# Two-layer graph network with layer norm, edge messages and softmax aggregation

A Trainium2 kernel in raw Bass, and a series of changes to it. Each change is traced through the code, then its result is given.

The kernel normalises 6250 node rows, applies a ReLU, stores the result as `table0`, and then walks the edges in 196 chunks of 1024. For each chunk GpSimd gathers source rows into one of the `RS` = 8 slots of `rows`, TensorE writes the edge product into `ea_ps`, VectorE adds the rows to it in `add_rows`, and `take_max` clamps the sum at zero into `msg`. TensorE sums the messages per destination window with one-hot matmuls, and VectorE adds the windows into `acc`, which feeds a two-matmul node update. The second layer forms softmax-weighted sums, either from count matrices or by gathering `table1`, as the flag `fast` chooses. Hand-written counting semaphores such as `rows_in`, `ea_done`, `add_done` and `msg_done` order the engines.

## The inputs

The reference program's inputs, by name, type and shape:

~~~text
x: float32 [6250, 96]
src: int32 [200000]
dst: int32 [200000]
edge_attr_96: float32 [200000, 96]
L0_gnn_W_edge: float32 [96, 96]
L0_gnn_b_edge: float32 [96]
L0_gnn_eps: float32 []
L0_gnn_W1: float32 [96, 96]
L0_gnn_b1: float32 [96]
L0_gnn_W2: float32 [96, 96]
L0_gnn_b2: float32 [96]
L1_gnn_W: float32 [96, 96]
L1_gnn_b: float32 [96]
~~~

## The kernel

This version passes the check below. Parts that the changes do not touch are left out, as marked.

~~~python
from contextlib import ExitStack
import math
import numpy as np
import concourse.bass as bass
from concourse import mybir
F32 = mybir.dt.float32
F16 = mybir.dt.float16
I16 = mybir.dt.int16
I32 = mybir.dt.int32
ALU = mybir.AluOpType
ACT = mybir.ActivationFunctionType
AX = mybir.AxisListType
P = 128
N = 6250
E = 200000
D = 96
NP = 125
NJ = N // NP
LN_EPS = 1e-5
MSG_EPS = 1e-7
T = 8
CE = T * P
T_END = -(-E // P) % T
NS = 4
RS = 8
IS = 16
NC = -(-E // (CE * NS)) * NS
HC = NC // 2
WIN = 128
WIN_LOG2 = 7
WN = 8
WC = WN * NJ
NB = -(-N // P)
BW = P // WN
BU = 6
FEAT = 5760
NE = 4
HIGH_ON_ACT = (2, 4)
NW2 = 2
NWIN = NB * BW
NPAD = NB * P - 1
NW = NPAD + 1 + WIN
MAXWIN = NW // WIN + 1
NT = NC * T
QT = -(-NT // P)
SC = 12
NSTEP = NC * SC
assert NSTEP > NT + NWIN - 1
GS = 3
GC = SC // GS
CB = 4
PW = 2
NPAIR = NWIN // PW
PB = CB // PW
OB = 4
SB = 392
assert NPAIR == SB and NPAIR % OB == 0
MW = 20
assert MW >= SC + GC + 2
MS = 5
LO_SCALE = 2048.0
P_SCALE = 0.25
COUNT_MAX = 2048.0
JG = 5
NG = NJ // JG
UC = 250
UP = UC // NJ
HB = 4
TH = T // 2
NU = 5
UN = NJ // NU
AU = 7
EVEN = NP // 16 * 16
def gnn_kernel(nc, x, src, dst, tile_src, tile_dst, edge_t, w_edge_t, b_edge, eps,
               w1_t, b1, w2_t, b2, wg, bg, out):
    table0 = nc.dram_tensor("table0", (N, D), F32, kind="Internal").ap()
    table1 = nc.dram_tensor("table1", (N, 2 * D), F32, kind="Internal").ap()
    residual = nc.dram_tensor("residual", (N, D), F32, kind="Internal").ap()
    counts = nc.dram_tensor("counts", (P, NWIN, WC), F16, kind="Internal").ap()
    with ExitStack() as ctx:
        def sb(name, shape, dt=F32):
            return ctx.enter_context(nc.sbuf_tensor(name, shape, dt))
        def sem(name):
            return ctx.enter_context(nc.semaphore(name))
        xs = sb("xs", [NP, NJ, D])
        features_buf = sb("features_buf", [P, NJ * D])
        hs = features_buf[0:NP, :].rearrange("p (j d) -> p j d", d=D)
        planes = sb("planes", [P, 2 * NW])
        acc = planes[0:D, :].rearrange("f (a n) -> f a n", a=2)
        zone = sb("zone", [P, NS * CE + SC * WC // 2])
        rows_buf = sb("rows_buf", [P, BW * WC])
        onehot = sb("onehot", [P, 2, T, WIN])
        onehot_x = sb("onehot_x", [P, T, WIN])
        index = sb("index", [P, IS, T], I32)
        dstf = sb("dstf", [P, NC * T])
        first_bc = sb("first_bc", [P, NC])
        rel_x = sb("rel_x", [P, T])
        win_step = sb("win_step", [P, MAXWIN])
        iota_w = sb("iota_w", [P, WIN])
        iota_c = sb("iota_c", [P, WC], I16)
        ident = sb("ident", [P, P])
        upper = sb("upper", [P, P])
        ones = sb("ones", [P, P])
        ones16 = sb("ones16", [P, P], F16)
        zeros = sb("zeros", [P, WC])
        iota_i = sb("iota_i", [P, P], I32)
        iota_d = sb("iota_d", [P, P], I32)
        iota_ti = sb("iota_ti", [P, QT], I32)
        iota_t = sb("iota_t", [P, QT])
        step_i = sb("step_i", [P, MAXWIN], I32)
        span = sb("span", [P, 2, NC])
        ends = sb("ends", [HC, 2, 2])
        dspan = sb("dspan", [HC, 2])
        ispan = sb("ispan", [HC, 2], I32)
        more_i = sb("more_i", [HC, 2], I32)
        more = sb("more", [HC, 2])
        diag = sb("diag", [HC, 2, HC])
        meta = sb("meta", [1, NC, MW], I32)
        tail = sb("tail", [1, NC + 1, 3], I32)
        ready = sb("ready", [1, NPAIR], I32)
        tstat = sb("tstat", [P, 3, QT])
        tstat_i = sb("tstat_i", [P, 3, QT], I32)
        tile_win = sb("tile_win", [P, 3, QT])
        disorder = sb("disorder", [P, QT])
        bad = sb("bad", [P, 4])
        good = sb("good", [P, 3])
        reach = sb("reach", [P, QT])
        last_win = sb("last_win", [P, QT])
        row_sum = sb("row_sum", [P, NPAIR])
        fast = sb("fast", [1, 1], I32)
        exp_bias = sb("exp_bias", [P, 1])
        wet = sb("wet", [P, D])
        w1s = sb("w1s", [D, D])
        w2s = sb("w2s", [D, D])
# ... lines 135 to 147 left out
        soft = sb("soft", [P, 2, 4, 2 * D])
        rows = rows_buf[:, 0:RS * T * D].rearrange("p (s t d) -> p s t d", s=RS, t=T)
        rows_x = rows_buf[:, 0:NS * T * 2 * D].rearrange("p (s t d) -> p s t d", s=NS, t=T)
        edges = zone[:, 0:NS * CE].rearrange("p (s e) -> p s e", s=NS)
        pair_hot = zone[:, NS * CE:].bitcast(F16).rearrange("p (s c) -> p s c", s=SC)
# ... lines 153 to 175 left out
        HJ = NJ // 2
# ... lines 177 to 183 left out
        ps = ctx.enter_context(nc.psum_tensor("ps", [P, 8, 512], F32))
# ... lines 185 to 188 left out
        x_in = [sem(f"x_in{u}") for u in range(NU)]
        filled = sem("filled")
        w_in = sem("w_in")
        dst_in = sem("dst_in")
# ... lines 193 to 210 left out
        bad_ready = sem("bad_ready")
        bad_ps = sem("bad_ps")
        most_ready = sem("most_ready")
        before_ps = sem("before_ps")
        tail_out = sem("tail_out")
        part_ready = sem("part_ready")
        part_cast = sem("part_cast")
        row_out = sem("row_out")
        mask_ready = sem("mask_ready")
        mask_used = sem("mask_used")
        tile_ps = sem("tile_ps")
        part_ps = sem("part_ps")
        ready_ps = sem("ready_ps")
        part_out = sem("part_out")
        epsp_ready = sem("epsp_ready")
        turned = sem("turned")
        turned_out = sem("turned_out")
        hidden_ps = sem("hidden_ps")
        hidden_out = sem("hidden_out")
        node_ps = sem("node_ps")
        node_out = sem("node_out")
        fast_ready = sem("fast_ready")
        update_ready = sem("update_ready")
        out_done = sem("out_done")
        vchain = sem("vchain")
        gathers_begun = sem("gathers_begun")
        iota_moved = sem("iota_moved")
        index_in = [sem(f"index_in{h}") for h in range(2)]
        edges_in = [sem(f"edges_in{h}") for h in range(2)]
        rows_in = [sem(f"rows_in{u}") for u in range(RS)]
        x_index = [sem(f"x_index{h}") for h in range(2)]
        x_rows = [sem(f"x_rows{u}") for u in range(NS)]
        ea_done = sem("ea_done")
        add_done = sem("add_done")
        msg_done = sem("msg_done")
        onehot_done = sem("onehot_done")
        sum_done = sem("sum_done")
        acc_done = sem("acc_done")
        layer_summed = sem("layer_summed")
        x_first = [sem(f"x_first{l}") for l in range(2)]
        x_onehot = [sem(f"x_onehot{l}") for l in range(2)]
        x_sum = [sem(f"x_sum{l}") for l in range(2)]
        x_acc = [sem(f"x_acc{l}") for l in range(2)]
        row_done = sem("row_done")
        pair_done = sem("pair_done")
        step_done = sem("step_done")
        moved = sem("moved")
        cleared = sem("cleared")
        first_clear = sem("first_clear")
        stored = [sem(f"stored{u}") for u in range(OB)]
        logit_ready = sem("logit_ready")
        exp_ready = sem("exp_ready")
        stage_ready = sem("stage_ready")
        stage_out = sem("stage_out")
        fexp_ready = sem("fexp_ready")
        exp_high = [sem(f"exp_high{k}") for k in range(2)]
        exp_low = sem("exp_low")
        weighted_ready = sem("weighted_ready")
# ... lines 269 to 284 left out
        def load(engine, row, lo, n, most):
            regs = [engine.alloc_register(engine_name(engine) + f"_reg{k}") for k in range(n)]
            engine.reg_load(regs, row[0:1, bass.ds(lo, n)])
            values = [engine.snap(r, min_val=0, max_val=m) for r, m in zip(regs, most)]
            for r in regs:
                engine.free_register(r)
            return values
        def at_least_zero(engine, value, most):
            reg = engine.alloc_register(engine_name(engine) + "_low")
            engine.reg_alu(reg, value, 0, ALU.max)
            bounded = engine.snap(reg, min_val=0, max_val=most)
            engine.free_register(reg)
            return bounded
        names = [0]
        def engine_name(engine):
            names[0] += 1
            return f"meta{names[0]}"
        flat_meta = meta[:, :, :].rearrange("a c m -> a (c m)")
        flat_tail = tail[:, :, :].rearrange("a c m -> a (c m)")
        def by_column(buf):
            return buf.rearrange("f (p j) -> f j p", j=NJ)
        def turned_group(dest, g):
            return [(by_column(dest)[:, g * JG + j0:g * JG + j0 + n, :],
                     ps[0:D, 2 * (g % 2) + b, 0:n * P].rearrange("f (j p) -> f j p", p=P)[:, :, 0:NP])
                    for b, j0, n in ((0, 0, 4), (1, 4, 1))]
        def fast_of(engine):
            engine.wait_ge(fast_ready, 1)
            return engine.value_load(fast[0:1, 0:1], min_val=0, max_val=1)
        def tile_groups(b):
            return range(max(0, b * SB - NWIN) // P, min(QT, (b * SB + SB - 1) // P + 1))
        def by_tile(buf, dt):
            return buf.bitcast(dt).rearrange("p (q e) -> p q e", q=QT)
        own_rows = table0
        def wait_high(engine, u):
            on_act = u in HIGH_ON_ACT
            engine.wait_ge(exp_high[on_act], sum((v in HIGH_ON_ACT) == on_act for v in range(u + 1)))
        t1 = table1.rearrange("(p j) d -> p j d", j=NJ)
        block = ctx.enter_context(nc.Block())
        @block.sync
        def _(sp):
            def load_index(c, half):
                u = half * (IS // 2)
                sp.dma_start(index[:, u:u + IS // 2, :].rearrange("p s t -> p (s t)"),
                             src[:, bass.ds(c * T, T * IS // 2)]).then_inc(index_in[half], 16)
            def load_edges(c, half):
                u = half * (NS // 2)
                sp.dma_start(edges[0:D, u:u + NS // 2, :].rearrange("f s e -> f (s e)"),
                             edge_t[:, bass.ds(c * CE, CE * NS // 2)]).then_inc(edges_in[half], 16)
            nodes = x.rearrange("(p j) d -> p j d", j=NJ)
            for u in range(NU):
# ... lines 335 to 350 left out
            def edges_after(c, half):
                sp.wait_ge(ea_done, c + 2)
                load_edges(c + NS, half)
            def index_after(c, half):
                sp.wait_ge(add_done, c + 2 * RS)
                load_index(c + IS, half)
            with sp.Fori(0, NC // IS - 1) as i:
                for u in range(0, IS, 2):
                    edges_after(i * IS + u, u // 2 % 2)
                    if u % RS == RS - 2:
                        index_after(i * IS + (u + 2 - RS), u // RS)
            for c in range(NC - IS - NS, NC - NS, 2):
                edges_after(c, c // 2 % 2)
                if c == NC - NS - IS + RS - 2:
                    index_after(c + 2 - RS, 0)
            with sp.If(fast_of(sp) > 0):
                def block_load(b):
                    sp.dma_start(blocks[b % 3], counts[:, b * BW:(b + 1) * BW, :].rearrange("p w c -> p (w c)")
                                 ).then_inc(block_in[b % 3], 16)
                def own_store(u):
                    sp.wait_ge(features, NU + u + 1)
                    for part in (slice(0, EVEN), slice(EVEN, NP)):
                        sp.dma_start(own_rows.rearrange("(p j) d -> p j d", j=NJ)[part, units[u], :],
                                     hs[part, units[u], :]).then_inc(own_out, 16)
# ... lines 375 to 389 left out
                for b in range(3, NB):
                    sp.wait_ge(block_ps, b)
                    block_load(b)
            with sp.Else():
                for half in range(2):
                    sp.wait_ge(stage_ready, half + 1)
                    sp.dma_start(t1[:, half * HJ:(half + 1) * HJ, :], stage).then_inc(stage_out, 16)
                sp.wait_ge(node_out, 2 * NG)
                sp.dma_start(out.rearrange("(p j) d -> p j d", j=NJ), xs[:, :, :]).then_inc(out_done, 16)
                sp.wait_ge(out_done, 16)
            sp.end_ifs()
        @block.gpsimd
        def _(pool):
            nc.gpsimd.iota(iota_d[:, :], pattern=[[1, P]], base=0, channel_multiplier=-1).then_inc(iota_ready, 1)
            nc.gpsimd.iota(iota_i[:, :], pattern=[[1, P]], base=0, channel_multiplier=0).then_inc(iota_ready, 1)
            nc.gpsimd.iota(iota_ti[:, :], pattern=[[P, QT]], base=0, channel_multiplier=1).then_inc(iota_ready, 1)
            nc.gpsimd.iota(step_i[:, :], pattern=[[WIN, MAXWIN]], base=WIN,
                           channel_multiplier=0).then_inc(iota_ready, 1)
            nc.gpsimd.memset(ones[:, :], 1.0).then_inc(filled, 1)
            nc.gpsimd.memset(ones16[:, :], 1.0).then_inc(filled, 1)
            nc.gpsimd.iota(iota_s, pattern=[[1, NSTEP]], base=0, channel_multiplier=0,
                           allow_small_or_imprecise_dtypes=True).then_inc(iota_ready, 1)
            nc.gpsimd.iota(iota_c[:, :], pattern=[[1, WC]], base=0, channel_multiplier=0,
                           allow_small_or_imprecise_dtypes=True).then_inc(iota_ready, 1)
            nc.gpsimd.memset(zeros[:, :], 0.0).then_inc(filled, 1)
            pool.wait_ge(filled, 3)
            pool.wait_ge(iota_ready, 6)
            nc.gpsimd.memset(node_t[D:P, :, :], 1.0).then_inc(filled, 1)
            pool.wait_ge(scaled, NU)
            nc.gpsimd.memset(zone[D:P, 0:NS * CE], 1.0).then_inc(filled, 1)
            def gather(into, table, at, signal, tiles=T):
                for t in range(tiles):
                    nc.gpsimd.indirect_dma_start(
                        out=into[:, t, :], out_offset=None, in_=table,
                        in_offset=bass.IndirectOffsetOnAxis(ap=at[:, t:t + 1], axis=0)).then_inc(signal, 16)
            def chunk_rows(i, u, tiles=T):
                pool.wait_ge(add_done, i * IS + (u + 1))
                if u % RS == 0:
                    pool.wait_ge(index_in[u // RS], (i + 1) * 16)
                pool.sem_inc(gathers_begun, 1)
                gather(rows[:, u % RS], table0, index[:, u], rows_in[u % RS], tiles)
            pool.wait_ge(table_out, 2 * NU * 16)
            with pool.Fori(0, NC // IS) as i:
                for u in range(IS):
                    chunk_rows(i, u)
            for u in range(NC % IS - 1):
                chunk_rows(NC // IS, u)
            chunk_rows(NC // IS, NC % IS - 1, T_END)
            with pool.If(fast_of(pool) < 1):
                pool.wait_ge(step_done, SC + NSTEP)
                nc.gpsimd.memset(zone[D:P, NS * CE:NB * P], 1.0).then_inc(ones_ready, 1)
                pool.wait_ge(stage_out, 32)
                with pool.Fori(0, NC // NS) as i:
                    for u in range(NS):
                        pool.wait_ge(sum_done, i * NS + (u + NC + 2))
                        pool.wait_ge(x_index[u // 2], (i + 1) * 16)
                        pool.sem_inc(gathers_begun, 1)
                        gather(rows_x[:, u], table1, index[:, u], x_rows[u])
            pool.end_ifs()
        @block.tensor
        def _(pe):
            pe.sem_inc(sum_done, NS)
            pe.sem_inc(step_done, SC)
            pe.sem_inc(mask_used, MS)
            pe.sem_inc(block_ps, 2)
            def transposes(layer):
                for g in range(NG):
                    pe.wait_ge(features, layer * NU + g * JG // UN + 1)
                    if layer == 0 and (g + 1) * JG % UN == 0:
                        pe.wait_ge(more_features, g * JG // UN + 1)
                    if g >= 2:
                        pe.wait_ge(turned_out, layer * NG + g - 1)
                    for k in range(JG):
                        last = nc.tensor.transpose(
                            ps[0:D, 2 * (g % 2) + k // 4, (k % 4) * P:(k % 4) * P + NP],
                            hs[:, g * JG + k, :], ident[0:NP, 0:NP])
                    last.then_inc(turned, 1)
            def sums(layer, u, into, hot, tiles=range(T)):
                values = (msg[:, u % 2], rows_x[:, u])[layer]
                for part in range(layer + 1):
                    for t in tiles:
                        last = nc.tensor.matmul(into[:, part * WIN:(part + 1) * WIN],
                                                values[:, t, part * D:(part + 1) * D],
                                                hot[:, t, :], start=(t == 0), stop=(t == T - 1))
                return last
            def more_sums(layer, u, more_of, before_of):
                with pe.If(more_of > 0):
                    with pe.Fori(0, more_of) as k:
                        pe.wait_ge(x_onehot[layer], before_of + k + 1)
                        sums(layer, u, sum_ps[u % 2], onehot_x[:, :, :]).then_inc(x_sum[layer], 1)
            def edge_linear(u, half):
                for t in range(half * TH, (half + 1) * TH):
                    last = nc.tensor.matmul(ea_ps[:, half, (t % TH) * D:(t % TH + 1) * D],
                                            edges[:, u, t * P:(t + 1) * P], wet[:, :], start=True, stop=True)
                return last
            def count_checks(g):
                if g == 0:
                    pe.wait_ge(bad_ready, 2)
                    nc.tensor.transpose(ps[0:1, 6, 0:P], bad[:, 2:3], ident[:, :]).then_inc(bad_ps, 1)
            def node_layer(ready, n_ready, inputs, weight, layer):
                pe.wait_ge(ready, n_ready)
                for g in range(NG):
                    if g >= 4:
                        pe.wait_ge(node_out, layer * NG + g - 3)
                    for k in range(JG):
                        last = nc.tensor.matmul(ps[0:NP, g % 4, k * D:(k + 1) * D],
                                                inputs[:, g * JG + k, :], weight[:, :],
                                                start=True, stop=True)
                    last.then_inc(node_ps, 1)
                    if layer == 0:
                        count_checks(g)
            pe.wait_ge(const_ready, 1)
            pe.wait_ge(filled, 4)
            pe.wait_ge(span_ready, 1)
            for q in range(2):
# ... lines 505 to 510 left out
            for half in range(2):
                nc.tensor.matmul(ps[0:1, 7, half * HC:(half + 1) * HC], ends[:, 0, half:half + 1],
                                 ident[0:HC, 0:HC], start=True, stop=True)
                nc.tensor.matmul(ps[0:1, 7, NC + half * HC:NC + (half + 1) * HC], more[:, half:half + 1],
                                 ident[0:HC, 0:HC], start=True, stop=True)
            nc.tensor.matmul(ps[0:1, 5, 0:HC], more[:, 0:1], upper[0:HC, 0:HC], start=True, stop=True)
            nc.tensor.matmul(ps[0:1, 5, HC:NC], more[:, 0:1], ones[0:HC, 0:HC], start=True, stop=False)
            nc.tensor.matmul(ps[0:1, 5, HC:NC], more[:, 1:2], upper[0:HC, 0:HC], start=False, stop=True)
            nc.tensor.matmul(ps[:, 4, 0:NC], ones[0:HC, :], diag[:, :, :].rearrange("p a b -> p (a b)"),
                             start=True, stop=True).then_inc(meta_ps, 1)
            pe.wait_ge(most_ready, 1)
            nc.tensor.matmul(ps[:, 6, P:P + QT], after, tstat[:, 1, :], start=True, stop=True)
            nc.tensor.matmul(ps[:, 6, 2 * P:2 * P + QT], corner, tstat[:, 1, :], start=True, stop=True
                             ).then_inc(before_ps, 1)
            pe.wait_ge(bad_ready, 1)
            nc.tensor.matmul(ps[:, 6, 0:1], ones[:, :], bad[:, 0:1], start=True, stop=True).then_inc(bad_ps, 1)
            pe.wait_ge(turned_out, NG)
            pe.wait_ge(tail_out, 5)
# ... lines 529 to 570 left out
            pe.wait_ge(edges_in[0], 16)
            pe.wait_ge(filled, 5)
            edge_linear(0, 0)
            edge_linear(0, 1).then_inc(ea_done, 1)
            pe.wait_ge(meta_ready, 1)
            def count_steps(c, u, g, banks, free):
                pe.wait_ge(pair_done, c * GC + (g + 1))
                pe.wait_ge(cleared, free)
                for k in range(GS):
                    nc.tensor.matmul(count_ps[:, bass.ds(banks[k], WC)], row_hot[:, u % 2, g * GS + k, :],
                                     pair_hot[:, g * GS + k, :], start=False, stop=False,
                                     skip_group_check=True).then_inc(step_done, 1)
            def steps_of(c):
                values = load(pe, flat_meta, c * MW, SC + GC + 2,
                              [(CB - 1) * 512] * SC + [NPAIR] * GC + [MAXWIN, NC * MAXWIN])
                free = [at_least_zero(pe, values[SC + g], NPAIR) for g in range(GC)]
                more_of, before_of = values[SC + GC:]
                return ([(values[g * GS:(g + 1) * GS], free[g]) for g in range(GC)],
                        [more_of, at_least_zero(pe, before_of, NC * MAXWIN)])
            def chunk(i, u, ends=False):
                c = i * NS + u
                v = (u + 1) % NS
# ... lines 593 to 595 left out
                pe.wait_ge(msg_done, c + 1)
                pe.wait_ge(edges_in[v // 2], (i + (1 if v else 2)) * 16)
                edge_linear(v, 0)
                count_steps(c, u, 1, *steps[1])
                edge_linear(v, 1).then_inc(ea_done, 1)
                pe.wait_ge(onehot_done, c + 1)
                pe.wait_ge(acc_done, c + 1)
# ... lines 603 to 629 left out
            for k in range(N // UC):
                if k >= HB:
                    pe.wait_ge(hidden_out, k - HB + 1)
                nc.tensor.matmul(ps[0:D, k % HB, 0:UC], w1s[:, :], acc[:, 0, k * UC:(k + 1) * UC],
                                 start=True, stop=True).then_inc(hidden_ps, 1)
                if k % HB == HB - 1 and k // HB < GC:
                    count_steps(NC - 1, NS - 1, k // HB, *last_steps[k // HB])
            node_layer(hidden_out, N // UC, uT.rearrange("f (j p) -> f j p", j=NJ), w2s, 0)
            with pe.If(fast_of(pe) > 0):
# ... lines 639 to 647 left out
                def turn(b, u):
                    pe.wait_ge(soft_done, b + 3)
                    pe.wait_ge(soft_added, b + 1)
                    nc.tensor.transpose(ps[0:D, 2 + u % 2, 0:P], soft[:, u % 2, 3, 0:D], ident[:, :]
                                        ).then_inc(soft_turned, 1)
                def finish(b, u):
                    pe.wait_ge(soft_added, b + 3)
                    pe.wait_ge(final_ready, b + 1)
                    nc.tensor.matmul(ps[:, 4 + u % 2, 0:D], node_t[0:D + 1, u % 2, :], wgs[:, :],
                                     start=True, stop=True).then_inc(final_ps, 1)
                for b in range(2):
                    pe.wait_ge(block_in[b], 16)
# ... lines 660 to 679 left out
            with pe.Else():
                pe.wait_ge(node_out, NG)
                transposes(1)
                with pe.Fori(0, NC // NS) as i:
                    for u in range(NS):
                        c = i * NS + u
                        more_of, before_of = load(pe, flat_tail, c * 3 + 3, 2, [MAXWIN, NC * MAXWIN])
                        before_of = at_least_zero(pe, before_of, NC * MAXWIN)
                        pe.wait_ge(x_rows[u], (i + 1) * (16 * T))
                        pe.wait_ge(onehot_done, c + (1 + NC))
                        pe.wait_ge(acc_done, c + (1 + NC))
# ... lines 691 to 696 left out
        def _(act):
# ... lines 698 to 700 left out
            def deviation_of(layer, u):
                act.wait_ge(variance, layer * NU + u + 1)
                nc.scalar.activation(deviations[:, units[u]], mean_var[:, units[u], 1], ACT.Sqrt,
                                     bias=ln_eps[0:NP, 0:1]).then_inc(deviation, 1)
            def feature(layer, u):
                act.wait_ge(scaled, layer * NU + u + 1)
                for j in range(u * UN, u * UN + (AU, UN)[layer]):
                    last = nc.scalar.activation(hs[:, j, :], xs[:, j, :], ACT.Relu, scale=inverse[:, j:j + 1],
                                                bias=shift[:, j:j + 1])
                last.then_inc(features, 1)
            def norm(layer, store):
                deviation_of(layer, 0)
                for u in range(1, NU):
                    deviation_of(layer, u)
                    feature(layer, u - 1)
                    store(u - 1)
                feature(layer, NU - 1)
                store(NU - 1)
            def table_store(u):
                act.wait_ge(features, u + 1)
                act.wait_ge(more_features, u + 1)
                for part in (slice(0, EVEN), slice(EVEN, NP)):
                    act.dma_start(table0.rearrange("(p j) d -> p j d", j=NJ)[part, units[u], :],
                                  hs[part, units[u], :]).then_inc(table_out, 16)
            def load_index(c, half):
                u = half * (NS // 2)
                act.dma_start(index[:, u:u + NS // 2, :].rearrange("p s t -> p (s t)"),
                              src[:, bass.ds(c * T, T * NS // 2)]).then_inc(x_index[half], 16)
            act.wait_ge(eps_ready, 1)
            nc.scalar.activation(ln_eps[:, 1:2], ln_eps[:, 0:1], ACT.Sqrt)
# ... lines 731 to 753 left out
            def close(p, k, needed):
# ... lines 755 to 757 left out
                nc.scalar.activation(count_out[:, k], bank, ACT.Copy,
                                     accum_out=row_sum[:, bass.ds(p, 1)]).then_inc(moved, 1)
                act.wait_ge(moved, p + 1)
                nc.scalar.activation(bank, zeros[:, :].rearrange("p (w c) -> p w c", w=1).to_broadcast([P, PW, WC]),
                                     ACT.Copy).then_inc(cleared, 1)
                act.dma_start(counts[:, bass.ds(p * PW, PW), :], count_out[:, k]).then_inc(stored[k], 16)
            act.wait_ge(table_out, 2 * NU * 16)
            act.wait_ge(filled, 5)
            act.wait_ge(first_clear, 1)
            act.wait_ge(meta_ready, 1)
# ... lines 768 to 789 left out
                def exp_high_of(u):
                    act.wait_ge(fexp_ready, u + 1)
                    nc.scalar.activation(table16[0:NP, units[u], 2 * D:3 * D], exps[:, u % NE], ACT.Copy,
                                         scale=1.0 / LO_SCALE).then_inc(exp_high[1], 1)
                def product_high(u):
                    act.wait_ge(weighted_ready, u + 1)
                    nc.scalar.activation(table16[0:NP, units[u], 0:D], products[:, u % NW2], ACT.Copy,
                                         scale=1.0 / LO_SCALE).then_inc(weighted_high, 1)
# ... lines 798 to 812 left out
                def rows_of(s):
                    n = min(P, N - s * P)
                    return n, slice(s * P, s * P + n)
                def residual_load(s):
                    n, rows_at = rows_of(s)
                    if s >= 2:
                        act.dma_start(own[0:n, s % BU, :], own_rows[rows_at, :]).then_inc(residual_in[s % BU], 16)
                    act.dma_start(final[0:n, s % BU, :], residual[rows_at, :]).then_inc(residual_in[s % BU], 16)
# ... lines 821 to 850 left out
        def _(dve):
            def chained(signal):
                steps = [0]
                def chain(ins):
                    steps[0] += 1
                    ins.then_inc(signal, 1)
                    dve.wait_ge(signal, steps[0])
                return chain
            chain = chained(vchain)
            def moments_of(layer, u):
                for j in range(u * UN, (u + 1) * UN):
                    last = nc.vector.bn_stats(out=moments[:, j, :], in_=xs[:, j, :])
                chain(last)
                for j in range(u * UN, (u + 1) * UN):
                    last = nc.vector.bn_aggr(out=mean_var[:, j, :], in_=moments[:, j, :])
                last.then_inc(variance, 1)
            def scale_of(layer, u):
                dve.wait_ge(deviation, layer * NU + u + 1)
                chain(nc.vector.reciprocal(inverse[:, units[u]], deviations[:, units[u]]))
                nc.vector.scalar_tensor_tensor(shift[:, units[u]], mean_var[:, units[u], 0], -1.0,
                                               inverse[:, units[u]], ALU.mult, ALU.mult).then_inc(scaled, 1)
            def features_of(u):
# ... lines 873 to 878 left out
                nc.vector.tensor_scalar(rest, rest, 0.0, None, ALU.max).then_inc(more_features, 1)
            def hot(into, n, columns, numbers=iota_w[:, :]):
                return nc.vector.tensor_tensor(
                    into, numbers.rearrange("p (a j) -> p a j", a=1).to_broadcast([P, n, P]),
                    columns.rearrange("p (k a) -> p k a", a=1).to_broadcast([P, n, P]), ALU.is_equal)
            def add_window(layer, sums_of, first):
                window = acc[:, 0:layer + 1, bass.ds(first, WIN)]
                return nc.vector.tensor_tensor(
                    window, window, sums_of[:, 0:(layer + 1) * WIN].rearrange("f (a w) -> f a w", w=WIN), ALU.add)
            def take_sums(layer, u, c, values):
# ... lines 889 to 893 left out
                with dve.If(n > 0):
                    with dve.Fori(0, n) as k:
# ... lines 896 to 902 left out
                        at = nc.s_assert_within(
                            first + (k + 1) * WIN, 0, NPAD,
                            skip_runtime_bounds_check_because="it is at most the chunk's last node")
                        add_window(layer, sum_ps[u % 2], at).then_inc(x_acc[layer], 1)
                        dve.wait_ge(x_acc[layer], before + k + 1)
            def add_node(layer, g):
                dve.wait_ge(node_ps, layer * NG + g + 1)
                part = xs[:, g * JG:(g + 1) * JG, :].rearrange("p j d -> p (j d)")
                nc.vector.tensor_tensor(part, part, ps[0:NP, g % 4, 0:JG * D], ALU.add).then_inc(node_out, 1)
# ... lines 912 to 1013 left out
            def tile_masks(b, done):
                for q in tile_groups(b):
                    done += 1
                    dve.wait_ge(mask_used, done)
                    nc.vector.tensor_scalar(masks[:, (done - 1) % MS, :], step_tile[:, b * SB:(b + 1) * SB],
                                            iota_t[:, q:q + 1], None, ALU.is_equal).then_inc(mask_ready, 1)
                return done
# ... lines 1021 to 1025 left out
                chain(nc.vector.tensor_tensor(neg_win, step_tile[:, these], iota_s[:, these], ALU.subtract))
                dve.wait_ge(part_ps, b + 1)
                bank = 3 * (b % 2)
                chain(nc.vector.scalar_tensor_tensor(step_pair[:, these], neg_win, float(WC), ps[:, bank + 1, 0:SB],
                                                     ALU.mult, ALU.add))
                nc.vector.scalar_tensor_tensor(step_pair[:, these], ps[:, bank, 0:SB], 512.0, step_pair[:, these],
                                               ALU.mult, ALU.add).then_inc(part_out, 1)
            step_win = step_tile[0:1, :].bitcast(I32)
            chain(nc.vector.tensor_tensor(step_win, iota_s[0:1, :], step_tile[0:1, :], ALU.subtract))
            pair_no = meta[:, :, SC:SC + GC]
            chain(nc.vector.tensor_scalar(pair_no, step_win.rearrange("a (c g s) -> a c g s", g=GC, s=GS)[:, :, :, GS - 1],
                                          PW.bit_length() - 1, None, ALU.logical_shift_right))
            nc.vector.tensor_scalar(pair_no, pair_no, 1, None, ALU.add)
            nc.vector.tensor_scalar(meta[:, :, 0:SC], step_win.rearrange("a (c s) -> a c s", s=SC), CB - 1, 9,
                                    ALU.bitwise_and, ALU.logical_shift_left).then_inc(meta_ready, 1)
            dve.wait_ge(turned_out, NG)
            dve.wait_ge(row_out, NSTEP // SB)
            for k in range(2):
                nc.vector.tensor_copy(iota_ps[k], iota_w[:, :]).then_inc(iota_moved, 1)
            dve.wait_ge(iota_moved, 2)
            dve.wait_ge(meta_ready, 1)
            dve.wait_ge(tail_out, 5)
            by_bank = ea_ps.rearrange("p a (b d) -> p a b d", d=D)
            def add_rows(i, u):
                dve.wait_ge(ea_done, i * IS + (u + 1))
                into = rows[:, u % RS].rearrange("p (a b) d -> p a b d", b=TH)
                rounds = i * (IS // RS) + (1 + u // RS)
                dve.wait_ge(rows_in[u % RS], rounds * (16 * T))
                nc.vector.tensor_tensor(by_bank, by_bank, into, ALU.add).then_inc(add_done, 1)
            def last_rows(c):
                ea = by_bank[:, 0, 0:T_END, :]
                dve.wait_ge(ea_done, c + 1)
                dve.wait_ge(rows_in[c % RS], (c // RS) * (16 * T) + 16 * T_END)
                nc.vector.tensor_tensor(ea, ea, rows[:, c % RS, 0:T_END, :], ALU.add).then_inc(add_done, 1)
                dve.wait_ge(add_done, c + RS + 1)
                nc.vector.tensor_scalar(msg[:, c % 2, 0:T_END, :], ea, 0.0, None, ALU.max).then_inc(msg_done, 1)
            def take_max(i, u):
                dve.wait_ge(add_done, i * IS + (u + RS + 1))
                dve.wait_ge(sum_done, i * IS + (u + 3))
                nc.vector.tensor_scalar(msg[:, u % 2].rearrange("p (a b) d -> p a b d", b=TH), by_bank,
                                        0.0, None, ALU.max).then_inc(msg_done, 1)
            def edge_hots(i, u):
                dve.wait_ge(sum_done, i * IS + (u + 3))
                hot(onehot[:, u % 2], T, dstf[:, bass.ds(i * (IS * T) + u * T, T)], iota_ps[u % 2]
                    ).then_inc(onehot_done, 1)
            def row_hots(i, u):
                hot(row_hot[:, u % 2], SC, step_row[:, bass.ds(i * (IS * SC) + u * SC, SC)], iota_ps[u % 2]
                    ).then_inc(row_done, 1)
            def pair_hots(i, u, g):
                dve.wait_ge(step_done, i * (IS * SC) + (u * SC + (g + 1) * GS))
                for k in range(g * GS, (g + 1) * GS):
                    last = nc.vector.tensor_scalar(pair_hot[:, k, :], iota_c[:, :],
                                                   step_pair[:, bass.ds(i * (IS * SC) + (u * SC + k), 1)], None,
                                                   ALU.is_equal)
                last.then_inc(pair_done, 1)
            limits = [MAXWIN, NC * MAXWIN, NPAD]
            def period(i, u, last_values):
                pair_hots(i, u, 0)
                edge_hots(i, u + 1)
                pair_hots(i, u, 1)
# ... lines 1086 to 1091 left out
            def next_rows(i, u):
                add_rows(i, u + 1)
                take_max(i, u + 1)
            def half_turn(i, u0, skip, ends=False):
                values = load(dve, flat_tail, i * (3 * IS) + u0 * 3 + 3 * skip, 3 * (NS - skip), limits * (NS - skip))
                values = [None] * skip + [values[3 * k:3 * k + 3] for k in range(NS - skip)]
# ... lines 1098 to 1102 left out
                if not ends:
                    period(i, u0 + u, values[u])
                    next_rows(i, u0 + u)
                else:
                    last_rows(NC - 1)
                    for g in range(GC - 1):
# ... lines 1109 to 1114 left out
            half_turn(0, 0, 1)
            with dve.Fori(0, NC // IS - 1) as i:
                for u0 in range(NS, IS + NS, NS):
                    half_turn(i, u0, 0)
# ... lines 1119 to 1156 left out
                def weigh(u):
                    dve.wait_ge(fexp_ready, u + 1)
                    if u >= NW2:
                        dve.wait_ge(weighted_high, u - NW2 + 1)
                        dve.wait_ge(parts_ready, u - NW2 + 1)
                    nc.vector.scalar_tensor_tensor(products[:, u % NW2], hs[:, units[u], :], P_SCALE, exps[:, u % NE],
                                                   ALU.mult, ALU.mult).then_inc(weighted_ready, 1)
                def exp_high_of(u):
                    dve.wait_ge(fexp_ready, u + 1)
                    nc.vector.tensor_scalar(table16[0:NP, units[u], 2 * D:3 * D], exps[:, u % NE], 1.0 / LO_SCALE, None,
                                            ALU.mult).then_inc(exp_high[0], 1)
                def exp_rest(u):
                    wait_high(dve, u)
                    nc.vector.scalar_tensor_tensor(table16[0:NP, units[u], 3 * D:4 * D],
                                                   table16[0:NP, units[u], 2 * D:3 * D], -LO_SCALE, exps[:, u % NE],
                                                   ALU.mult, ALU.add).then_inc(exp_low, 1)
                def product_rest(u):
                    dve.wait_ge(weighted_ready, u + 1)
                    dve.wait_ge(weighted_high, u + 1)
                    nc.vector.scalar_tensor_tensor(table16[0:NP, units[u], D:2 * D], table16[0:NP, units[u], 0:D],
                                                   -LO_SCALE, products[:, u % NW2],
                                                   ALU.mult, ALU.add).then_inc(parts_ready, 1)
# ... lines 1179 to 1224 left out
                def add_aggregate(b, slot):
                    dve.wait_ge(soft_turned, b + 1)
                    nc.vector.tensor_copy(node_t[0:D, slot, :], ps[0:D, 2 + slot, 0:P]).then_inc(soft_added, 1)
                def add_final(b, u, i, n=P):
                    dve.wait_ge(final_ps, b + 1)
                    to = final[0:n, u % BU, :]
                    nc.vector.tensor_tensor(to, to, ps[0:n, 4 + u % 2, 0:D], ALU.add).then_inc(final_ready, 1)
# ... lines 1232 to 1241 left out
            with dve.Else():
# ... lines 1243 to 1257 left out
                with dve.Fori(0, NC // NS) as i:
                    for u in range(NS):
                        c = i * NS + u
                        values = load(dve, flat_tail, c * 3 + 3, 3, limits)
                        dve.wait_ge(sum_done, c + (3 + NC))
                        hot(onehot[:, u % 2], T, dstf[:, bass.ds(c * T, T)]).then_inc(onehot_done, 1)
                        if u:
                            take_sums(1, u - 1, c - 1, last_values)
# ... lines 1266 to 1277 left out
_ORDER = ("x", "src", "dst", "tile_src", "tile_dst", "edge_t", "w_edge_t", "b_edge", "eps",
          "w1_t", "b1", "w2_t", "b2", "wg", "bg")
def kernel(x, src, dst, edge_attr_96, L0_gnn_W_edge, L0_gnn_b_edge, L0_gnn_eps, L0_gnn_W1, L0_gnn_b1,
           L0_gnn_W2, L0_gnn_b2, L1_gnn_W, L1_gnn_b):
    import concourse.bacc as bacc
    from concourse.bass_utils import run_bass_kernel_spmd
    def tiles(a, n, pad):
        full = np.full((n * P,), pad, np.int32)
        full[:E] = np.asarray(a)
        return full.reshape(n, P)
    def by_tile(t):
        return np.ascontiguousarray(t.reshape(QT, P, P).transpose(1, 0, 2).reshape(P, QT * P))
# ... lines 1290 to 1311 left out
    args = [nc.dram_tensor(k, arrays[k].shape, mybir.dt.from_np(arrays[k].dtype), kind="ExternalInput").ap()
            for k in _ORDER]
    out = nc.dram_tensor("out", (N, D), F32, kind="ExternalOutput").ap()
# ... lines 1315 to 1318 left out
~~~

## The check

Each version is built for the chip and then run in the instruction-level simulator with its race detector on. The run must end, and the outputs must be finite and agree with the reference within bounds. A version can fail by a data race (a PSUM bank conflict among them), a semaphore race, a deadlock, NaN or inf, wrong values, a read of memory that it has not written, or a refusal by the build. The simulator fills memory that was never written with NaN and refuses most reads of bytes that still belong to an earlier tile.

## Change 1, to the kernel above

~~~diff
--- before.py
+++ after.py
@@ -67,6 +67,7 @@
 UP = UC // NJ
 HB = 4
 TH = T // 2
+TL = T - 1
 NU = 5
 UN = NJ // NU
 AU = 7
@@ -238,6 +239,7 @@
         index_in = [sem(f"index_in{h}") for h in range(2)]
         edges_in = [sem(f"edges_in{h}") for h in range(2)]
         rows_in = [sem(f"rows_in{u}") for u in range(RS)]
+        last_in = [sem(f"last_in{u}") for u in range(RS)]
         x_index = [sem(f"x_index{h}") for h in range(2)]
         x_rows = [sem(f"x_rows{u}") for u in range(NS)]
         ea_done = sem("ea_done")
@@ -417,24 +419,30 @@
             nc.gpsimd.memset(node_t[D:P, :, :], 1.0).then_inc(filled, 1)
             pool.wait_ge(scaled, NU)
             nc.gpsimd.memset(zone[D:P, 0:NS * CE], 1.0).then_inc(filled, 1)
-            def gather(into, table, at, signal, tiles=T):
+            def gather(into, table, at, signal, last, tiles=T):
                 for t in range(tiles):
                     nc.gpsimd.indirect_dma_start(
                         out=into[:, t, :], out_offset=None, in_=table,
-                        in_offset=bass.IndirectOffsetOnAxis(ap=at[:, t:t + 1], axis=0)).then_inc(signal, 16)
-            def chunk_rows(i, u, tiles=T):
-                pool.wait_ge(add_done, i * IS + (u + 1))
+                        in_offset=bass.IndirectOffsetOnAxis(ap=at[:, t:t + 1], axis=0)).then_inc(signal if t < TL else last, 16)
+            def chunk_rows(i, u, paced=True, tiles=T):
+                c = i * IS + u
+                if u:
+                    pool.wait_ge(rows_in[(u - 1) % RS], i * (2 * 16 * TL) + ((u - 1) // RS + 1) * (16 * TL))
+                if paced:
+                    pool.wait_ge(ea_done, c - (RS - 2))
                 if u % RS == 0:
-                    pool.wait_ge(index_in[u // RS], (i + 1) * 16)
+                    pool.wait_ge(index_in[u % IS // RS], (i + (u // IS + 1)) * 16)
                 pool.sem_inc(gathers_begun, 1)
-                gather(rows[:, u % RS], table0, index[:, u], rows_in[u % RS], tiles)
+                gather(rows[:, u % RS], table0, index[:, u % IS], rows_in[u % RS], last_in[u % RS], tiles)
             pool.wait_ge(table_out, 2 * NU * 16)
-            with pool.Fori(0, NC // IS) as i:
-                for u in range(IS):
+            for u in range(RS):
+                chunk_rows(0, u, False)
+            with pool.Fori(0, (NC - RS) // IS) as i:
+                for u in range(RS, RS + IS):
                     chunk_rows(i, u)
-            for u in range(NC % IS - 1):
-                chunk_rows(NC // IS, u)
-            chunk_rows(NC // IS, NC % IS - 1, T_END)
+            for u in range(RS + (NC - RS) // IS * IS, NC - 1):
+                chunk_rows(0, u)
+            chunk_rows(0, NC - 1, tiles=T_END)
             with pool.If(fast_of(pool) < 1):
                 pool.wait_ge(step_done, SC + NSTEP)
                 nc.gpsimd.memset(zone[D:P, NS * CE:NB * P], 1.0).then_inc(ones_ready, 1)
@@ -444,7 +452,7 @@
                         pool.wait_ge(sum_done, i * NS + (u + NC + 2))
                         pool.wait_ge(x_index[u // 2], (i + 1) * 16)
                         pool.sem_inc(gathers_begun, 1)
-                        gather(rows_x[:, u], table1, index[:, u], x_rows[u])
+                        gather(rows_x[:, u], table1, index[:, u], x_rows[u], x_rows[u])
             pool.end_ifs()
         @block.tensor
         def _(pe):
@@ -1050,12 +1058,13 @@
                 dve.wait_ge(ea_done, i * IS + (u + 1))
                 into = rows[:, u % RS].rearrange("p (a b) d -> p a b d", b=TH)
                 rounds = i * (IS // RS) + (1 + u // RS)
-                dve.wait_ge(rows_in[u % RS], rounds * (16 * T))
+                dve.wait_ge(rows_in[u % RS], rounds * (16 * TL))
+                dve.wait_ge(last_in[u % RS], rounds * 16)
                 nc.vector.tensor_tensor(by_bank, by_bank, into, ALU.add).then_inc(add_done, 1)
             def last_rows(c):
                 ea = by_bank[:, 0, 0:T_END, :]
                 dve.wait_ge(ea_done, c + 1)
-                dve.wait_ge(rows_in[c % RS], (c // RS) * (16 * T) + 16 * T_END)
+                dve.wait_ge(rows_in[c % RS], (c // RS) * (16 * TL) + 16 * T_END)
                 nc.vector.tensor_tensor(ea, ea, rows[:, c % RS, 0:T_END, :], ALU.add).then_inc(add_done, 1)
                 dve.wait_ge(add_done, c + RS + 1)
                 nc.vector.tensor_scalar(msg[:, c % 2, 0:T_END, :], ea, 0.0, None, ALU.max).then_inc(msg_done, 1)
~~~

The change signals each full chunk's last gather tile on new `last_in` semaphores, makes `chunk_rows` wait for the previous chunk's other tiles, and paces it on `ea_done` instead of `add_done`. Two things are to be checked: whether `ea_done` at `c - (RS - 2)` implies that chunk `c - RS` has been added out of its `rows` slot, and whether every `rows_in` and `last_in` wait matches the increments issued.

`pool.wait_ge(ea_done, c - (RS - 2))` asks for c - 6 increments. One increment is made for chunk 0 before the loop. Each later one comes from `edge_linear(v, 1).then_inc(ea_done, 1)`, which stands behind `pe.wait_ge(msg_done, c + 1)` for the chunk before it. Increment c - 6 is therefore the product of chunk c - 7, issued after the messages of chunk c - 8. `next_rows` puts `add_rows` before `take_max` on VectorE's queue, with a wait on `add_done` between them, so chunk c - 8 has been added. It held slot c % 8, the slot now refilled. Chunks 0 to 7 fill eight different slots.

A full chunk raises `rows_in` by 7 × 16 = 112 and `last_in` by 16, which `add_rows` multiplies by `rounds`. Pool's wait for chunk c - 1 is 224i + 112((u - 1) // 8 + 1), that chunk's whole round. The loops issue 8 + 176 + 11 + 1 = 196 chunks. Chunk 195 has three tiles, all below `TL`, so slot 3 ends at 24 × 112 + 48 = 2736, the value in `last_rows`.

Verdict: it passes the check.

Result: the version passed the check.

## Change 2, on top of change 1

~~~diff
--- before.py
+++ after.py
@@ -67,7 +67,6 @@
 UP = UC // NJ
 HB = 4
 TH = T // 2
-TL = T - 1
 NU = 5
 UN = NJ // NU
 AU = 7
@@ -239,7 +238,6 @@
         index_in = [sem(f"index_in{h}") for h in range(2)]
         edges_in = [sem(f"edges_in{h}") for h in range(2)]
         rows_in = [sem(f"rows_in{u}") for u in range(RS)]
-        last_in = [sem(f"last_in{u}") for u in range(RS)]
         x_index = [sem(f"x_index{h}") for h in range(2)]
         x_rows = [sem(f"x_rows{u}") for u in range(NS)]
         ea_done = sem("ea_done")
@@ -419,21 +417,19 @@
             nc.gpsimd.memset(node_t[D:P, :, :], 1.0).then_inc(filled, 1)
             pool.wait_ge(scaled, NU)
             nc.gpsimd.memset(zone[D:P, 0:NS * CE], 1.0).then_inc(filled, 1)
-            def gather(into, table, at, signal, last, tiles=T):
+            def gather(into, table, at, signal, tiles=T):
                 for t in range(tiles):
                     nc.gpsimd.indirect_dma_start(
                         out=into[:, t, :], out_offset=None, in_=table,
-                        in_offset=bass.IndirectOffsetOnAxis(ap=at[:, t:t + 1], axis=0)).then_inc(signal if t < TL else last, 16)
+                        in_offset=bass.IndirectOffsetOnAxis(ap=at[:, t:t + 1], axis=0)).then_inc(signal, 16)
             def chunk_rows(i, u, paced=True, tiles=T):
                 c = i * IS + u
-                if u:
-                    pool.wait_ge(rows_in[(u - 1) % RS], i * (2 * 16 * TL) + ((u - 1) // RS + 1) * (16 * TL))
                 if paced:
                     pool.wait_ge(ea_done, c - (RS - 2))
                 if u % RS == 0:
                     pool.wait_ge(index_in[u % IS // RS], (i + (u // IS + 1)) * 16)
                 pool.sem_inc(gathers_begun, 1)
-                gather(rows[:, u % RS], table0, index[:, u % IS], rows_in[u % RS], last_in[u % RS], tiles)
+                gather(rows[:, u % RS], table0, index[:, u % IS], rows_in[u % RS], tiles)
             pool.wait_ge(table_out, 2 * NU * 16)
             for u in range(RS):
                 chunk_rows(0, u, False)
@@ -452,7 +448,7 @@
                         pool.wait_ge(sum_done, i * NS + (u + NC + 2))
                         pool.wait_ge(x_index[u // 2], (i + 1) * 16)
                         pool.sem_inc(gathers_begun, 1)
-                        gather(rows_x[:, u], table1, index[:, u], x_rows[u], x_rows[u])
+                        gather(rows_x[:, u], table1, index[:, u], x_rows[u])
             pool.end_ifs()
         @block.tensor
         def _(pe):
@@ -1058,13 +1054,12 @@
                 dve.wait_ge(ea_done, i * IS + (u + 1))
                 into = rows[:, u % RS].rearrange("p (a b) d -> p a b d", b=TH)
                 rounds = i * (IS // RS) + (1 + u // RS)
-                dve.wait_ge(rows_in[u % RS], rounds * (16 * TL))
-                dve.wait_ge(last_in[u % RS], rounds * 16)
+                dve.wait_ge(rows_in[u % RS], rounds * (16 * T))
                 nc.vector.tensor_tensor(by_bank, by_bank, into, ALU.add).then_inc(add_done, 1)
             def last_rows(c):
                 ea = by_bank[:, 0, 0:T_END, :]
                 dve.wait_ge(ea_done, c + 1)
-                dve.wait_ge(rows_in[c % RS], (c // RS) * (16 * TL) + 16 * T_END)
+                dve.wait_ge(rows_in[c % RS], (c // RS) * (16 * T) + 16 * T_END)
                 nc.vector.tensor_tensor(ea, ea, rows[:, c % RS, 0:T_END, :], ALU.add).then_inc(add_done, 1)
                 dve.wait_ge(add_done, c + RS + 1)
                 nc.vector.tensor_scalar(msg[:, c % 2, 0:T_END, :], ea, 0.0, None, ALU.max).then_inc(msg_done, 1)
~~~

The change removes `last_in` and the wait on the previous chunk's gathers, so that all tiles signal `rows_in` again and only `ea_done` and `index_in` pace `chunk_rows`. Two things are to be checked: whether the `ea_done` wait alone keeps a gather from overwriting a `rows` slot before `add_rows` has read it, and whether each `rows_in` wait is reached only once every gather of its round has landed.

For chunk c from 8 on, Pool still executes `pool.wait_ge(ea_done, c - (RS - 2))`, a wait for c - 6 increments. The PE makes increment c - 6 with the edge product of chunk c - 7, and it starts that product only once `msg_done` has reached c - 7, which includes the messages of chunk c - 8. `take_max` writes those messages after `add_rows` of the same chunk, with `dve.wait_ge(add_done, i * IS + (u + RS + 1))` between them. The last reader of slot c % 8 has finished before the gather writes it. Chunks 0 to 7 go to eight separate slots.

Each full chunk adds 8 × 16 = 128 to its slot's `rows_in`, and `add_rows` waits for `rounds * (16 * T)`. Chunk c + 8, the next on that semaphore, needs `ea_done` at c + 2, hence the messages of chunk c, so none of its increments can exist at that wait. Every gather of the rounds so far must have landed. For chunk 195, slot 3 receives 24 × 128 + 3 × 16 = 3120, exactly what `last_rows` awaits.

Verdict: it passes the check.

Result: the version passed the check.

## Change 3, on top of change 2

~~~diff
--- before.py
+++ after.py
@@ -424,6 +424,8 @@
                         in_offset=bass.IndirectOffsetOnAxis(ap=at[:, t:t + 1], axis=0)).then_inc(signal, 16)
             def chunk_rows(i, u, paced=True, tiles=T):
                 c = i * IS + u
+                if u:
+                    pool.wait_ge(rows_in[(u - 1) % RS], i * (2 * 16 * T) + ((u - 1) // RS * (16 * T) + 16 * (T - 1)))
                 if paced:
                     pool.wait_ge(ea_done, c - (RS - 2))
                 if u % RS == 0:
~~~

The change makes `chunk_rows` wait, before each chunk but the first, until the previous chunk's `rows_in` semaphore has risen by `16 * (T - 1)` of its `16 * T`. Two things are to be checked: whether a wait at that value is well defined while all `T` gathers increment the same semaphore, and whether the value computed from `i` and `u` belongs to the round of chunk `c - 1`.

At u = 1 the added line waits for `rows_in[0]` to reach 0 + 0 + 16 × 7 = 112. Just before it, `gather` has issued eight indirect DMAs for chunk 0, each with `.then_inc(signal, 16)` on that semaphore, and no wait stands between them. The Trainium skill's page on DMA bandwidth and descriptors gives DMAs in flight no completion order, and it says that an intermediate count does not tell which bytes have landed. Any seven of the eight increments make 112, so the missing gather may be the last one or an earlier one. What releases Pool is undetermined: a semaphore race on `rows_in[0]`, at the first chunk that has a predecessor.

The round is right. Chunk c - 1 starts from 256i + 128((u - 1) // 8), and 112 lies inside that round's 128. No data depends on this wait, because `add_rows` waits for `rounds * (16 * T)` and `ea_done` guards the slot. A chip would only issue the next gathers at a varying time, but the check refuses the ambiguous wait.

Verdict: it fails with a semaphore race.

Result: the version failed with a semaphore race.

~~~text
SemaphoreRace: Pool (I-369) waits for semaphore $157 rows_in0 >= 112, which can be met by Pool (I-346) (incremented it to 16), Pool (I-349) (incremented it to 32), Pool (I-352) (incremented it to 48), Pool (I-355) (incremented it to 64), Pool (I-358) (incremented it to 80), Pool (I-361) (incremented it to 96), Pool (I-364) (incremented it to 112) and also by Pool (I-349) (incremented it to 32), Pool (I-352) (incremented it to 48), Pool (I-355) (incremented it to 64), Pool (I-358) (incremented it to 80), Pool (I-361) (incremented it to 96), Pool (I-364) (incremented it to 112), Pool (I-367) (incremented it to 128): on hardware the wait may pass after either.
~~~
